# A change to a kernel

A Trainium2 kernel in raw Bass. Each change is traced through the code before it is run; then its result is given, and at the end why.

## The inputs

From the reference program:

~~~python
kernel_name = 'mk_xattn_ffn_d1_seqx_r2_876ec2'
~~~

The reference program's inputs, by name, type and shape:

~~~text
x: float32 [4, 1024, 512]
ctx_1024: float32 [4, 2048, 512]
mask_BxS_bf1: bool [4, 1024]
L0_xattn_W_q: float32 [512, 512]
L0_xattn_W_k: float32 [512, 512]
L0_xattn_W_v: float32 [512, 512]
L0_xattn_W_o: float32 [512, 512]
L0_ffn_rhs: float32 [512, 512]
~~~

## The kernel

This version passes the check below. Parts that the changes do not touch are left out, as marked.

~~~python
import math
from contextlib import ExitStack
import concourse.bass as bass
from concourse import mybir
F32, F32R, BF16, U8, I32 = mybir.dt.float32, mybir.dt.float32r, mybir.dt.bfloat16, mybir.dt.uint8, mybir.dt.int32
ALU, ACT, AX = mybir.AluOpType, mybir.ActivationFunctionType, mybir.AxisListType
B, SQ, SK, D, H = 4, 1024, 2048, 512, 16
DH = D // H
G = 4
P = 128
KC = D // P
QB = 512
KT = SK // P
STEPS = 2 * KT
LAG = 2
RING = 4
CTX_HALF = 256
ROWS = 256
EPS = 1e-5
ROUND = 1.5 * 2 ** 23
CLIP = 50.0
SAFE_NORMS = 0.96 * CLIP * CLIP * DH
CREDIT = 1
THIRDS = 3
BOTH = {
# ... lines 26 to 33 left out
    24: [("N", 2, "q"), ("V", 1, 0, 0)], 25: [("whole", 1), ("V", 1, 0, 1)], 26: [("V", 1, 0, 2), ("bound",)],
    27: [("next_orows",), ("T", 1), ("V", 1, 1, 0)], 28: [("V", 1, 1, 1)], 29: [("V", 1, 1, 2), ("flag",)],
    30: [("F", 1), ("split", 2)],
}
ALONE = {
    0: [("load_raw", 1), ("load_x", 1), ("K", 0, 0)], 1: [("load_raw", 2), ("K", 0, 1)],
    2: [("K", 0, 2), ("stats", 0)], 3: [("K", 0, 3), ("apply", 0)], 4: [("X", 0), ("stats", 1), ("V", 0, 0, 0)],
    5: [("N", 0, "k"), ("apply", 1), ("X", 1)], 6: [("load_x", 2), ("Q", 0)], 7: [("Q", 1)], 8: [("Q", 2)], 9: [("Q", 3)],
    10: [("split", 1), ("V", 0, 1, 0)], 11: [("N", 2, "q")],
    12: [("K", 1, 0)], 13: [("K", 1, 1)], 14: [("K", 1, 2)], 15: [("K", 1, 3)],
    16: [("split", 2), ("V", 1, 0, 0)], 17: [("N", 1, "k"), ("bound",), ("V", 1, 1, 0), ("flag",)],
}
for at, done in tuple(ALONE.items()):
    ALONE[at] = [q for p in done for q in ([p[:-1] + (third,) for third in range(THIRDS)] if p[0] == "V" else [p])]
PIECES = "KVXQOTFN"
SOON = "KQN"
STAGE_C = ("O", "T", "F", "next_orows", "load_xr", "quant", "whole")
DIRECT = (4, 8)
class Segment:
    def __init__(self, a, b, c, prev, more, batches, parts, direct=(), last_a=False):
        self.a, self.b, self.c = a, b, c
        self.prev = prev
        self.last_a = last_a
        self.more = more
        self.batches, self.parts = batches, parts
        self.n = (batches[1] - batches[0]) * (parts[1] - parts[0])
        self.plan = BOTH if b else ALONE
        assert all(kt < KT - RING for kt in direct)
        self.direct = direct
        self.added = [kt for kt in range(KT) if kt not in direct]
        self.adds = len(self.added) - 1
    def at(self, slot):
        return [p for p in self.plan.get(slot, []) if (self.c if p[0] in STAGE_C else self.a)]
    def pieces(self, slot):
        return [p for p in self.at(slot) if p[0] in PIECES]
    def tiles(self):
        out = []
        for slot in range(STEPS):
            for p in self.pieces(slot):
                if p[0] not in "VO" or p[-1] == 0:
                    out.append(p[:-1] if p[0] in "VO" else p)
        return out
    def nth(self, *tile):
        return self.tiles().index(tile) + 1
    def adds_to(self, kt):
        return max(self.added.index(kt), 1) if kt in self.added else None
SEGMENTS = [
# ... lines 81 to 89 left out
    Segment(0, 0, 0, 1, 0, (4, 5), (0, 1)),
]
FIRST_B, FIRST_C = (min(s for s, g in enumerate(SEGMENTS) if on(g)) for on in (lambda g: g.b, lambda g: g.c))
for before, segment in zip(SEGMENTS, SEGMENTS[1:]):
    segment.direct_before = before.direct
    assert segment.n == 1 or not segment.prev or segment.direct == before.direct
COUNTS = {
    "x_loaded": (32, 0, 0), "raw_loaded": (32, 0, 0), "orows_loaded": (0, 0, 32), "xr_loaded": (0, 0, 32),
    "k_loaded0": (0, 64, 0), "k_loaded1": (0, 64, 0), "k_loaded2": (0, 64, 0), "k_loaded3": (0, 64, 0),
    "v_loaded0": (0, 16, 0), "v_loaded1": (0, 16, 0), "v_loaded2": (0, 16, 0), "v_loaded3": (0, 16, 0),
    "q_loaded0": (0, 64, 0), "q_loaded1": (0, 64, 0),
    "hi_stored0": (96, 0, 0), "hi_stored1": (96, 0, 0), "lo_stored0": (96, 0, 0), "lo_stored1": (96, 0, 0),
    "v_stored": (64, 0, 0), "o_stored": (0, 64, 0), "y_stored": (0, 0, 32),
    "bound_gathered": (16, 0, 0),
    "denoms_spread": (0, 32, 0), "recips_stored": (0, 32, 0), "recips_loaded": (0, 32, 0),
    "scores_full": (0, 64, 0), "step_summed": (0, 32, 0), "acc_summed": (0, 2, 0),
    "tile_full": (21, 0, 6),
    "squared": (12, 0, 0),
    "exp_done": (0, 64, 0), "ctx_hi_done": (2, 0, 0), "hi_done": (14, 0, 0), "v_copied": (4, 0, 0), "qT_copied": (0, 0, 2),
    "denoms_copied": (0, 2, 0), "sums_copied": (0, 2, 0),
    "norms_read": (3, 0, 0), "bound_ready": (1, 0, 0), "flag_ready": (1, 0, 0),
    "probs_ready": (0, 64, 0), "add_done": (0, None, 0), "ctx_split": (2, 0, 0), "lo_done": (14, 0, 0), "recips_ready": (0, 2, 0),
    "dve_chain": (7, 0, 14), "var_ready": (2, 0, 2), "xn_ready": (2, 0, 0),
    "x1_done": (0, 0, 2), "rounded": (0, 0, 2), "q8_ready": (0, 0, 2), "y_scaled": (0, 0, 2),
    "rstd_ready": (2, 0, 2), "y_added": (0, 0, 2),
    "attn_normed": (0, 4, 0), "attn_split": (0, 2, 0),
}
class Counter:
    def __init__(self, sems, s, it):
        self.sems, self.it, self.s = sems, it, s
        self.seg = SEGMENTS[s] if s < len(SEGMENTS) else None
    def per(self, name, seg):
        a, b, c = COUNTS[name]
        if name == "add_done":
            b = 4 * seg.adds
        return a * seg.a + b * seg.b + c * seg.c
    def wait_alone(self, eng, name, k):
        self.wait(eng, name, k)
        eng.sem_inc(self.sems["waits_alone"], 1)
    def wait(self, eng, name, k):
        base = CREDIT + sum(self.per(name, g) * g.n for g in SEGMENTS[:self.s]) + k
        if self.seg is None or self.seg.n == 1:
            if base >= 1:
                eng.wait_ge(self.sems[name], base)
            return
        per = self.per(name, self.seg)
        assert base >= 1, (name, k, self.s)
        eng.wait_ge(self.sems[name], self.it * per + base if per else base)
def program(nc, x, ctxT, mask, wqT, wkT, wvT, woT, rhsT, out):
    es = ExitStack()
    with es:
        def sb(name, shape, dt=F32):
            return es.enter_context(nc.sbuf_tensor(name, shape, dt))
        def pb(name, shape, dt=F32):
            return es.enter_context(nc.psum_tensor(name, shape, dt))
        def sem(name):
            return es.enter_context(nc.semaphore(name))
        k_parts = nc.dram_tensor("k_parts", (B * G, 2, P, SK), F32).ap()
        q_parts = nc.dram_tensor("q_parts", (B * G, 2, P, SQ), F32).ap()
        v_parts = nc.dram_tensor("v_parts", (B * G, P, KT, P), F32).ap()
        o_parts = nc.dram_tensor("o_parts", (B * G, 2, P, SQ), F32).ap()
        recip_row = nc.dram_tensor("recip_row", (G, QB), F32).ap()
# ... lines 152 to 163 left out
        q_stack = sb("q_stack", [P, 2, G, QB], F32R)
        v_sb = sb("v_sb", [P, KT, P])
        probs = sb("probs", [P, RING, G, QB])
        acc = sb("acc", [P, G, QB])
        raw = sb("raw", [P, KC, CTX_HALF])
        ctx_hi = sb("ctx_hi", [P, KC, CTX_HALF], F32R)
        ctx_lo = sb("ctx_lo", [P, KC, CTX_HALF], F32R)
        stage_hi = sb("stage_hi", [P, 2, ROWS], F32R)
        stage_lo = sb("stage_lo", [P, 2, ROWS], F32R)
        v_stage = sb("v_stage", [P, D])
        row_hi = sb("row_hi", [P, KC, ROWS], F32R)
        row_lo = sb("row_lo", [P, KC, ROWS], F32R)
        x_in = sb("x_in", [P, D])
# ... lines 177 to 180 left out
        stats = sb("stats", [P, 6])
# ... lines 182 to 195 left out
        head_sum = sb("head_sum", [P, G, H], BF16)
# ... lines 197 to 201 left out
        rhs_raw = acc
        rhs_q8 = [(xr, normed)[c // 2][:, :].bitcast(BF16)[:, c % 2 * D:(c % 2 + 1) * D] for c in range(KC)]
        scale_diag = denoms
        ones_sq = sums[:, 0:P]
        split_alone = k_stack[:, :, :, :].rearrange("p a h t -> p a (h t)")[:, 0, :].rearrange("p (n k t) -> p n k t", n=2, k=KC)
        alone = v_sb[:, :, :].rearrange("p a b -> p (a b)")
        v_squares = v_stage[:, :].bitcast(BF16).rearrange("p (m t) -> p m t", m=KC)
        class Buffers:
            def __init__(self, seg, t):
                self.raw, self.hi, self.lo, self.x_in, self.squares = raw, ctx_hi, ctx_lo, x_in[:, :], v_squares
                if not seg.b:
                    self.squares = alone[:, 3 * D:4 * D].bitcast(BF16).rearrange("p (m t) -> p m t", m=KC)
                    if t == 1:
                        self.raw = alone[:, 0:KC * CTX_HALF].rearrange("p (k t) -> p k t", k=KC)
                        self.hi, self.lo = split_alone[:, 0], split_alone[:, 1]
                        self.x_in = alone[:, 2 * D:3 * D]
        scores = pb("scores", [P, 4, QB])
        wsum = pb("wsum", [P, QB])
# ... lines 220 to 222 left out
        sems = {n: sem(n) for n in names}
# ... lines 224 to 230 left out
        NCONST = 6
        def runs(eng, body, between):
            for s, seg in enumerate(SEGMENTS):
                if s in (FIRST_B, FIRST_C):
                    between(Counter(sems, s, 0))
                if seg.n == 1:
                    body(seg, Counter(sems, s, 0), 0)
                else:
                    with eng.Fori(0, seg.n) as it:
                        body(seg, Counter(sems, s, it), it)
        TAIL = SQ // P
# ... lines 242 to 254 left out
        def load_rows(sp, c):
            for part in range(2):
                sp.dma_start(t_rows[c % 2][part][:, :, :].bitcast(F32),
                             o_parts[(B - 1) * G:B * G, part, :, c * ROWS:(c + 1) * ROWS].rearrange("g p t -> p g t")) \
                    .then_inc(ts[f"rows_loaded{c}"], 16)
        def load_residuals(sp, ct, half):
            if half == 0:
                ct.wait_alone(sp, "step_summed", -LAG)
                ct.wait_alone(sp, "add_done", -1)
            sp.dma_start(t_x[:, half * 4:half * 4 + 4, :], x[first_tile + half * 4:first_tile + half * 4 + 4, :, :].rearrange("t p d -> p t d")) \
                .then_inc(ts[f"x_loaded{half}"], 16)
        def last_rows_sync(sp):
            t_start.wait_alone(sp, "o_stored", 0)
            for c in range(G // 2, G):
                sp.wait_ge(ts["o_full"], 2 * (c - 1))
                load_rows(sp, c)
            for t in range(TAIL):
                sp.wait_ge(ts["y_added"], t + 1)
                sp.dma_start(out[first_tile + t, :, :], t_n[:, t, :]).then_inc(ts["y_stored"], 16)
            sp.wait_ge(ts["y_stored"], 16 * TAIL)
            t_start.wait_alone(sp, "y_stored", 0)
        def last_rows_tensor(pe, three_passes):
            t_start.wait(pe, "exp_done", 0)
            def project(t):
                if t % 2 == 0:
                    pe.wait_ge(ts[f"rows_loaded{t // 2}"], 32)
                if t >= 4:
                    pe.wait_ge(ts["x1_done"], t - 3)
                hi, lo = t_rows[t // 2 % 2]
                rows = slice(t % 2 * P, (t % 2 + 1) * P)
                three_passes(scores[:, t % 4, :], (lambda kc: hi[:, kc, rows], lambda kc: lo[:, kc, rows]),
                             (lambda kc: w_hi["o"][:, kc, :], lambda kc: w_lo["o"][:, kc, :]), None).then_inc(ts["o_full"], 1)
            def transpose(t):
                pe.wait_ge(ts["q8_ready"], t + 1)
                if t >= 2:
                    pe.wait_ge(ts["qT_copied"], t - 1)
                for kc in range(KC):
                    last = nc.tensor.transpose(tile[:, t % 2, 0:QB // 2].bitcast(BF16)[:, kc * P:(kc + 1) * P],
                                               t_q8[:, t, kc * P:(kc + 1) * P], ident_bf[:, :])
                last.then_inc(ts["t_full"], 1)
            def feed_forward(t):
                pe.wait_ge(ts["qT_copied"], t + 1)
                if t >= 2:
                    pe.wait_ge(ts["y_scaled"], t - 1)
                elif t == 0:
                    t_start.wait(pe, "sums_copied", 0)
                for kc in range(KC):
                    last = nc.tensor.matmul((wsum, dsum)[t % 2][:, :], t_qT[:, t, kc, :], rhs_q[:, kc, :],
                                            start=(kc == 0), stop=(kc == KC - 1))
                last.then_inc(ts["f_full"], 1)
# ... lines 305 to 311 left out
            def apply(t):
                act.wait_ge(ts["shifted"], t + 1)
                nc.scalar.activation(t_n[:, t, :], t_x[:, t, :], ACT.Identity, bias=t_var[:, t:t + 1], scale=t_rstd[:, t:t + 1]) \
                    .then_inc(ts["applied"], 1)
            def whole(t):
                act.wait_ge(ts["rounded"], t + 1)
                nc.scalar.activation(t_q8[:, t, :], t_n[:, t, :], ACT.Copy, bias=-ROUND).then_inc(ts["q8_ready"], 1)
            def copy(t):
                act.wait_ge(ts["t_full"], t + 1)
                nc.scalar.copy(t_qT[:, t, :, :], tile[:, t % 2, 0:QB // 2].bitcast(BF16).rearrange("p (k t) -> p k t", k=KC)) \
                    .then_inc(ts["qT_copied"], 1)
# ... lines 323 to 328 left out
            def link(ins):
                nonlocal chain
                chain += 1
                ins.then_inc(ts["chain"], 1)
                dve.wait_ge(ts["chain"], chain)
            def residual(t):
                dve.wait_ge(ts[f"x_loaded{t // 4}"], 16)
                dve.wait_ge(ts["o_full"], t + 1)
                nc.vector.scalar_tensor_tensor(t_x[:, t, :], scores[:, t % 4, :], mask_f[:, first_tile + t:first_tile + t + 1],
                                               t_x[:, t, :], ALU.mult, ALU.add).then_inc(ts["x1_done"], 1)
                dve.wait_ge(ts["x1_done"], t + 1)
                link(nc.vector.bn_stats(t_stats[:, t, :], t_x[:, t, :]))
                link(nc.vector.bn_aggr(t_mean_var[:, t, :], t_stats[:, t, :]))
                nc.vector.tensor_scalar(t_var[:, t:t + 1], t_mean_var[:, t, 1:2], EPS, None, ALU.add).then_inc(ts["var_ready"], 1)
            def shift(t):
                dve.wait_ge(ts["rstd_ready"], t + 1)
                nc.vector.tensor_scalar(t_var[:, t:t + 1], t_rstd[:, t:t + 1], t_mean_var[:, t, 0:1], -1.0, ALU.mult, ALU.mult) \
                    .then_inc(ts["shifted"], 1)
            def quantise(t):
                dve.wait_ge(ts["applied"], t + 1)
                link(nc.vector.tensor_reduce(t_amax[:, t:t + 1], t_n[:, t, :], AX.X, ALU.max, apply_absolute_value=True))
                link(nc.vector.tensor_scalar(t_scale[:, t:t + 1], t_amax[:, t:t + 1], 1e-12, 1.0 / 127.0, ALU.max, ALU.mult))
                link(nc.vector.reciprocal(t_inv[:, t:t + 1], t_scale[:, t:t + 1]))
                nc.vector.tensor_scalar(t_n[:, t, :], t_n[:, t, :], t_inv[:, t:t + 1], ROUND, ALU.mult, ALU.add).then_inc(ts["rounded"], 1)
            def scale(t):
                dve.wait_ge(ts["f_full"], t + 1)
                nc.vector.scalar_tensor_tensor(t_n[:, t, :], (wsum, dsum)[t % 2][:, :], t_scale[:, t:t + 1], rhs_scale[:, :],
                                               ALU.mult, ALU.mult).then_inc(ts["y_scaled"], 1)
# ... lines 357 to 365 left out
            def power(t):
                pool.wait_ge(ts["var_ready"], t + 1)
                nc.gpsimd.tensor_tensor(t_rstd[:, t:t + 1], t_var[:, t:t + 1], minus_half[:, :], ALU.pow).then_inc(ts["rstd_ready"], 1)
            def add(t):
                pool.wait_ge(ts["y_scaled"], t + 1)
                nc.gpsimd.tensor_tensor(t_n[:, t, :], t_n[:, t, :], t_x[:, t, :], ALU.add).then_inc(ts["y_added"], 1)
# ... lines 372 to 379 left out
        def _(sp):
# ... lines 381 to 386 left out
            def load_last():
                sp.dma_start(rhs_raw[:, :, :], rhsT).then_inc(rhs_loaded, 16)
                sp.dma_start(mask_u8[:, :], mask).then_inc(mask_loaded, 16)
            def load_k(c, j, quarter):
                src = k_parts[bass.ds(j, 1), :, :, quarter * 4 * P:(quarter + 1) * 4 * P]
                for part in range(2):
                    for twice in range(2):
                        at = 64 * twice + 32 * part
                        sp.dma_start(k_stack[at:at + DH, quarter, :, :].bitcast(F32),
                                     src[:, part].rearrange("o (h d) t -> d (o h) t", d=DH)).then_inc(sems[f"k_loaded{quarter}"], 16)
            def load_v(j, quarter):
                sp.dma_start(v_sb[:, 4 * quarter:4 * quarter + 4, :],
                             v_parts[bass.ds(j, 1), :, 4 * quarter:4 * quarter + 4, :].rearrange("o p t n -> p (o t) n")) \
                    .then_inc(sems[f"v_loaded{quarter}"], 16)
            def load_q(j, qb):
                src = q_parts[bass.ds(j, 1), :, :, qb * QB:(qb + 1) * QB]
                for r in range(4):
                    sp.dma_start(q_stack[DH * r:DH * r + DH, qb, :, :].bitcast(F32),
                                 src[:, r // 2].rearrange("o (h d) t -> d (o h) t", d=DH)).then_inc(sems[f"q_loaded{qb}"], 16)
            def load_raw(dst, rows, half):
                sp.dma_start(dst, ctxT[bass.ds(rows, 1), :, :, half * CTX_HALF:(half + 1) * CTX_HALF].rearrange("o p k t -> p (o k) t")) \
                    .then_inc(sems["raw_loaded"], 16)
            def load_orows(b, c):
                for part, dst in ((0, row_hi), (1, row_lo)):
                    sp.dma_start(dst[:, :, :].bitcast(F32),
                                 o_parts[bass.ds((b - 1) * G, G), part, :, bass.ds(c * ROWS, ROWS)].rearrange("g p t -> p g t")) \
                        .then_inc(sems["orows_loaded"], 16)
            def iteration(seg, ct, b, c):
                j = b * G + c
                seen_hi = seen = stage = 0
                n_tile = {"V": 0}
                for slot in range(STEPS):
                    for p in seg.at(slot):
                        kind, t = p[0], p[-1]
                        if kind == "load_raw" and not (t == 2 and seg.last_a):
                            ct.wait_alone(sp, "ctx_split", t if seg.b else t - 1)
                            load_raw(Buffers(seg, t).raw[:, :, :], j + G + t // 2, t % 2)
                        elif kind == "next_orows":
# ... lines 425 to 437 left out
                            sp.dma_start(safe_row[:, :], safe[:, :]).then_inc(sems["bound_gathered"], 16)
                        elif kind == "load_x" and not (t == 2 and seg.last_a):
                            ct.wait_alone(sp, "tile_full", seg.nth("X", t - 1) if seg.b else 0 if t == 1 else seg.nth("X", 0))
                            sp.dma_start(Buffers(seg, t).x_in, x[bass.ds((j + G) * 2 + t, 1), :, :].rearrange("o p d -> p (o d)")) \
                                .then_inc(sems["x_loaded"], 16)
                    if slot == 0 and seg.b:
                        for n in ("hi_stored0", "hi_stored1", "lo_stored0", "lo_stored1", "v_stored"):
                            ct.wait_alone(sp, n, 0)
                        ct.wait_alone(sp, "scores_full", 0)
                        load_k(ct, j, 3)
                        load_q(j, 1)
                    if slot == 2 and seg.b:
                        ct.wait_alone(sp, "step_summed", 0)
# ... lines 451 to 462 left out
                    for first, k, on in ((0, 0, seg.prev), (KT, 1, seg.b)):
# ... lines 464 to 470 left out
                        if slot == first + 5:
                            ct.wait_alone(sp, "recips_ready", k)
                            sp.dma_start(recip_row.rearrange("h (a j) -> (h a) j", j=G * QB // P), recip_c[:, :]).then_inc(sems["recips_stored"], 16)
                        if slot == first + 6:
# ... lines 475 to 483 left out
                                    .then_inc(sems["o_stored"], 16)
                    for p in seg.pieces(slot):
                        kind = p[0]
                        if kind in "KQX":
                            seen_hi += 1
                        if kind in "KQ":
                            s = stage % 2
                            if kind == "K":
                                m, dst, width, at = p[2], k_parts, CTX_HALF, c * 2 * CTX_HALF + p[1] * CTX_HALF
                            else:
                                m, dst, width, at = p[1], q_parts, ROWS, c * ROWS
                            for part, ready, src, n in ((0, "hi_done", stage_hi, f"hi_stored{s}"), (1, "lo_done", stage_lo, f"lo_stored{s}")):
                                ct.wait_alone(sp, ready, seen_hi)
                                sp.dma_start(dst[bass.ds((b + 1) * G + m, 1), part, :, bass.ds(at, width)].rearrange("o p t -> (o p) t"),
                                             src[:, s, :].bitcast(F32)).then_inc(sems[n], 16)
                            stage += 1
                        if kind == "V" and p[3] == THIRDS - 1:
                            n_tile["V"] += 1
                            ct.wait_alone(sp, "v_copied", n_tile["V"])
                            sp.dma_start(v_parts[bass.ds((b + 1) * G, G), :, bass.ds(c * 4 + p[1] * 2 + p[2], 1), :].rearrange("g p o n -> p g (o n)"),
                                         v_stage[:, :].rearrange("p (g n) -> p g n", g=G)).then_inc(sems["v_stored"], 16)
                        if kind == "F":
                            ct.wait_alone(sp, "y_added", p[1] + 1)
                            sp.dma_start(out[bass.ds((j - G) * 2 + p[1], 1), :, :].rearrange("o p d -> p (o d)"), normed[:, :]) \
                                .then_inc(sems["y_stored"], 16)
            for s, seg in enumerate(SEGMENTS):
                if s == 0:
                    load_last()
                if s == len(SEGMENTS) - 1:
                    load_residuals(sp, Counter(sems, s, 0), 0)
                if s == FIRST_B:
                    first = Counter(sems, s, 0)
                    for n in ("hi_stored0", "hi_stored1", "lo_stored0", "lo_stored1", "v_stored"):
                        first.wait_alone(sp, n, 0)
                    for quarter in range(3):
                        load_k(first, 0, quarter)
                        if quarter == 0:
                            load_q(0, 0)
                        load_v(0, quarter)
# ... lines 523 to 539 left out
        def _(pe):
            pe.wait_ge(const_made, NCONST)
            pe.wait_ge(w_done, 3)
            def three_passes(dst, stat, mov, third):
                (sh, sl), (mh, ml) = stat, mov
                todo = [(kc, s, m) for kc in range(KC) for s, m in ((sh, mh), (sl, mh), (sh, ml))]
                size = len(todo) // THIRDS
                lo, hi = (0, len(todo)) if third is None else (third * size, (third + 1) * size)
                for n in range(lo, hi):
                    kc, s, m = todo[n]
                    last = nc.tensor.matmul(dst, s(kc), m(kc), start=(n == 0), stop=(n == len(todo) - 1))
                return last
            def body(seg, ct, it):
# ... lines 553 to 576 left out
                def scores_of(n):
                    qb, kt = divmod(n, KT)
                    if kt == 0:
                        ct.wait(pe, f"q_loaded{qb}", 64)
                    if qb == 0 and kt % 4 == 0:
                        ct.wait(pe, f"k_loaded{kt // 4}", 64)
                    for pair in range(2):
                        ct.wait(pe, "exp_done", 2 * n + pair - 1)
                        for h in (2 * pair, 2 * pair + 1):
                            last = nc.tensor.matmul(scores[:, h, :], k_stack[:, kt // 4, h, (kt % 4) * P:(kt % 4 + 1) * P],
                                                    q_stack[:, qb, h, :], start=True, stop=True)
                        last.then_inc(sems["scores_full"], 1)
# ... lines 589 to 609 left out
                for slot in range(STEPS):
                    if seg.b:
                        scores_of(slot)
                    for p in seg.pieces(slot):
# ... lines 614 to 626 left out
                        if kind == "K":
                            _, hf, m = p
                            ct.wait(pe, "ctx_split", hf + 1)
                            cols = slice(m * P, (m + 1) * P)
                            last = three_passes(tile[:, bank, 0:CTX_HALF],
                                                (lambda kc: w_hi["k"][:, kc, cols], lambda kc: w_lo["k"][:, kc, cols]),
                                                (lambda kc: ctx.hi[:, kc, :], lambda kc: ctx.lo[:, kc, :]), third)
                        elif kind == "V":
                            _, hf, t_, _h = p
                            ct.wait(pe, "ctx_split", hf + 1)
                            rows = slice(t_ * P, (t_ + 1) * P)
                            last = three_passes(tile[:, bank, :],
# ... lines 639 to 644 left out
                        elif kind == "Q":
                            m = p[1]
                            ct.wait(pe, "lo_done", lo_x1[0])
                            cols = slice(m * P, (m + 1) * P)
                            last = three_passes(tile[:, bank, 0:ROWS],
# ... lines 650 to 660 left out
                                last = nc.tensor.transpose(tile[:, bank, 0:QB // 2].bitcast(BF16)[:, kc * P:(kc + 1) * P],
                                                           q8[:, kc * P:(kc + 1) * P], ident_bf[:, :])
                        elif kind == "N":
                            sq += KC
                            ct.wait(pe, "squared", sq)
                            for m in range(KC):
                                last = nc.tensor.matmul(tile[0:H, bank, 0:ROWS], head_sum[:, m, :], ctx.squares[:, m, :],
                                                        start=(m == 0), stop=(m == KC - 1))
                        else:
                            ct.wait(pe, "qT_copied", p[1] + 1)
                            for kc in range(KC):
                                last = nc.tensor.matmul(tile[:, bank, :], qT[:, kc, :], rhs_q[:, kc, :],
                                                        start=(kc == 0), stop=(kc == KC - 1))
                        if full:
                            last.then_inc(sems["tile_full"], 1)
                    if seg.prev and slot < LAG or seg.b and slot >= LAG:
                        sums_of(slot - LAG)
            def between(ct):
                if ct.s == FIRST_B:
                    pe.wait_ge(diag_ready, KC)
                    for c in range(KC):
                        last = nc.tensor.matmul(scores[:, 0, c * P:(c + 1) * P], ones_sq, scale_diag[:, c * P:(c + 1) * P],
                                                start=True, stop=True)
                    last.then_inc(scale_full, 1)
                    pe.wait_ge(scale_copied, 1)
                    return
                for n in ("v_copied", "lo_done", "norms_read"):
                    ct.wait(pe, n, 0)
                for c in range(KC):
# ... lines 690 to 692 left out
                    for kc in range(KC):
                        last = nc.tensor.transpose(tile[:, c % 2, 0:QB // 2].bitcast(BF16)[:, kc * P:(kc + 1) * P],
                                                   rhs_q8[c][:, kc * P:(kc + 1) * P], ident_bf[:, :])
                    last.then_inc(rhs_tiles, 1)
                pe.wait_ge(rhs_copied, KC)
                pe.wait_ge(w_done, 4)
# ... lines 699 to 701 left out
        def _(act):
            def weight_hi(i, w):
                act.wait_ge(w_loaded[w], 16)
                nc.scalar.copy(w_hi[w][:, :, :], probs[:, i, :, :]).then_inc(w_hi_done, 1)
            start = Counter(sems, 0, 0)
            weight_hi(0, "k")
            start.wait(act, "raw_loaded", 16)
            nc.scalar.copy(ctx_hi[:, :, :], raw[:, :, :]).then_inc(sems["ctx_hi_done"], 1)
            weight_hi(1, "v")
            weight_hi(2, "q")
            def between(ct):
                if ct.s == FIRST_B:
                    weight_hi(3, "o")
                    act.wait_ge(scale_full, 1)
                    nc.scalar.copy(rhs_scale[:, :], scores[:, 0, :]).then_inc(scale_copied, 1)
                    return
                for c in range(KC):
                    act.wait_ge(rhs_tiles, c + 1)
                    nc.scalar.copy(rhs_q[:, :, c * P:(c + 1) * P],
                                   tile[:, c % 2, 0:QB // 2].bitcast(BF16).rearrange("p (k n) -> p k n", k=KC)).then_inc(rhs_copied, 1)
            def body(seg, ct, it):
                full = hi = v = t = stage = 0
                for slot in range(STEPS):
                    if seg.b:
                        kt = slot % KT
                        for pair in range(2):
                            ct.wait(act, "scores_full", 2 * slot + pair + 1)
                            if pair == 0 and (seg.prev or slot >= RING):
                                old = slot - RING
                                ct.wait(act, "step_summed", old + 1)
                                oq, ok = divmod(old % STEPS, KT)
                                if ok in seg.added:
                                    ct.wait(act, "add_done", 2 * (seg.adds * (2 * (old // STEPS) + oq) + seg.adds_to(ok)))
                            nc.scalar.activation(probs[:, slot % RING, 2 * pair:2 * pair + 2, :], scores[:, 2 * pair:2 * pair + 2, :],
                                                 ACT.Exp, scale=1.0 / math.sqrt(DH)).then_inc(sems["exp_done"], 1)
                    for p in seg.at(slot):
                        kind = p[0]
                        if kind == "split" and not (p[1] == 2 and seg.last_a):
                            hf = p[1]
                            ct.wait(act, "raw_loaded", 16 * (hf + 1))
                            if seg.b:
                                ct.wait(act, "tile_full", seg.nth("V", hf - 1, 1))
                            else:
                                ct.wait(act, "tile_full", seg.nth("V", 0, 1) if hf == 2 else 0)
                            buffers = Buffers(seg, hf)
                            nc.scalar.copy(buffers.hi[:, :, :], buffers.raw[:, :, :]).then_inc(sems["ctx_hi_done"], 1)
                        if kind == "whole":
                            ct.wait(act, "rounded", p[1] + 1)
                            nc.scalar.activation(q8[:, :], normed[:, :], ACT.Copy, bias=-ROUND).then_inc(sems["q8_ready"], 1)
                        if kind not in PIECES or kind in "VO" and p[-1] < THIRDS - 1:
                            continue
                        full += 1
                        bank = (full - 1) % 2
                        if kind in "KXQVT":
                            ct.wait(act, "tile_full", full)
                        if kind in "KQ":
                            s, u = stage % 2, stage // 2
                            ct.wait(act, f"hi_stored{s}", 16 * u)
                            ct.wait(act, "lo_done", max(hi - 1, 0))
                            nc.scalar.copy(stage_hi[:, s, :], tile[:, bank, 0:ROWS]).then_inc(sems["hi_done"], 1)
                            if seg.b:
                                ct.wait(act, "v_stored", 16 * v)
                            ct.wait(act, "hi_done", hi + 1)
                            nc.scalar.activation(Buffers(seg, 0).squares[:, p[-1], :], stage_hi[:, s, :].bitcast(F32), ACT.Square).then_inc(sems["squared"], 1)
                            stage += 1
                            hi += 1
                        elif kind == "X":
                            ct.wait(act, "tile_full", seg.nth("O", p[1]) if seg.c else 0)
                            nc.scalar.copy(row_hi[:, :, p[1] * P:(p[1] + 1) * P],
                                           tile[:, bank, :].rearrange("p (k t) -> p k t", k=KC)).then_inc(sems["hi_done"], 1)
                            hi += 1
                        elif kind == "V":
                            ct.wait(act, "v_stored", 16 * v)
                            nc.scalar.copy(v_stage[:, :], tile[:, bank, :]).then_inc(sems["v_copied"], 1)
                            v += 1
                        elif kind == "T":
                            nc.scalar.copy(qT[:, :, :], tile[:, bank, 0:QB // 2].bitcast(BF16).rearrange("p (k t) -> p k t", k=KC)) \
                                .then_inc(sems["qT_copied"], 1)
                    for first, k, on in ((0, 0, seg.prev), (KT, 1, seg.b)):
                        if on and slot == first + 1:
                            ct.wait(act, "acc_summed", k)
                            ct.wait(act, "attn_normed", 2 * (k - 1))
                            nc.scalar.copy(denoms[:, :], dsum[:, :]).then_inc(sems["denoms_copied"], 1)
                            ct.wait(act, "o_stored", 32 * (k - 1))
                            nc.scalar.copy(sums[:, :], wsum[:, :]).then_inc(sems["sums_copied"], 1)
            runs(act, body, between)
            last_rows_scalar(act)
        @block.vector
        def _(dve):
            chain = [0]
            def link(ins):
                chain[0] += 1
                ins.then_inc(rhs_chain, 1)
                dve.wait_ge(rhs_chain, chain[0])
# ... lines 796 to 803 left out
            def weight_lo(i, w):
                dve.wait_ge(w_hi_done, i + 1)
                nc.vector.tensor_tensor(w_lo[w][:, :, :], probs[:, i, :, :], w_hi[w][:, :, :].bitcast(F32), ALU.subtract).then_inc(w_done, 1)
            start = Counter(sems, 0, 0)
            weight_lo(0, "k")
            start.wait(dve, "ctx_hi_done", 1)
            nc.vector.tensor_tensor(ctx_lo[:, :, :], raw[:, :, :], ctx_hi[:, :, :].bitcast(F32), ALU.subtract).then_inc(sems["ctx_split"], 1)
# ... lines 811 to 830 left out
            def iteration(seg, ct, it, clip):
                links = adds = lo = stage = var = 0
                i_c = it + sum(g.n for g in SEGMENTS[:ct.s] if g.c)
                def link2(ins):
                    nonlocal links
                    links += 1
                    ins.then_inc(sems["dve_chain"], 1)
                    ct.wait(dve, "dve_chain", links)
                def layer_stats(src, u):
                    nonlocal var
                    link2(nc.vector.bn_stats(stats[:, :], src))
                    dve.sem_inc(sems["waits_alone"], 1)
                    link2(nc.vector.bn_aggr(mean_var[:, u, :], stats[:, :]))
                    ct.wait(dve, "rstd_ready", var)
                    nc.vector.tensor_scalar(var_eps[:, u:u + 1], mean_var[:, u, 1:2], EPS, None, ALU.add).then_inc(sems["var_ready"], 1)
                    var += 1
                lo_exp, hi_exp = math.exp(-CLIP), math.exp(CLIP)
                def row_work(p):
# ... lines 849 to 851 left out
                    if kind == "split" and not (t == 2 and seg.last_a):
                        ct.wait(dve, "ctx_hi_done", t + 1)
                        nc.vector.tensor_tensor(own.lo[:, :, :], own.raw[:, :, :], own.hi[:, :, :].bitcast(F32), ALU.subtract) \
                            .then_inc(sems["ctx_split"], 1)
                    elif kind == "stats":
                        ct.wait(dve, "x_loaded", 16 * (t + 1))
# ... lines 858 to 876 left out
                            .then_inc(sems["rounded"], 1)
                    if kind not in PIECES or kind in "VO" and p[-1] < THIRDS - 1:
                        return
                    full = seg.nth(*(p[:-1] if kind in "VO" else p))
                    bank = (full - 1) % 2
                    if kind in "KQ":
                        s, u = stage % 2, stage // 2
                        ct.wait(dve, "hi_done", lo + 1)
                        ct.wait(dve, f"lo_stored{s}", 16 * u)
                        nc.vector.tensor_tensor(stage_lo[:, s, :], tile[:, bank, 0:ROWS], stage_hi[:, s, :].bitcast(F32), ALU.subtract) \
                            .then_inc(sems["lo_done"], 1)
                        stage += 1
                        lo += 1
                    elif kind == "X":
                        ct.wait(dve, "hi_done", lo + 1)
                        cols = slice(t * P, (t + 1) * P)
                        nc.vector.tensor_tensor(row_lo[:, :, cols], tile[:, bank, :].rearrange("p (k t) -> p k t", k=KC),
                                                row_hi[:, :, cols].bitcast(F32), ALU.subtract).then_inc(sems["lo_done"], 1)
                        lo += 1
                    elif kind == "O":
# ... lines 897 to 903 left out
                    elif kind == "N":
                        ct.wait(dve, "tile_full", full)
                        nc.vector.tensor_reduce(norm[:, :], tile[0:H, bank, 0:ROWS], AX.X, ALU.max).then_inc(sems["norms_read"], 1)
                        ct.wait(dve, "norms_read", t + 1 if seg.b else (1, 3, 2)[t])
                        col = slice(0, 1) if p[2] == "k" else slice(1, 2)
# ... lines 909 to 913 left out
                for slot in range(STEPS):
# ... lines 915 to 918 left out
                    if seg.b:
                        qb, kt = divmod(slot, KT)
                        for pair in range(2):
# ... lines 922 to 924 left out
                            if clip:
                                nc.vector.tensor_scalar(now, now, hi_exp, lo_exp, ALU.min, ALU.max).then_inc(sems["probs_ready"], 1)
                                ct.wait(dve, "probs_ready", 2 * slot + pair + 1)
                            else:
                                dve.sem_inc(sems["probs_ready"], 1)
# ... lines 930 to 940 left out
                                nc.vector.tensor_tensor(acc[:, heads, :], other, now, ALU.add).then_inc(sems["add_done"], 1)
# ... lines 942 to 945 left out
                            nc.vector.reciprocal(recip_c[:, :], den_c[:, :]).then_inc(sems["recips_ready"], 1)
# ... lines 947 to 951 left out
            def body(seg, ct, it):
                if not seg.b:
                    iteration(seg, ct, it, False)
                    return
                ct.wait_alone(dve, "flag_ready", 0)
                is_safe = dve.value_load(all_safe[0:1, 0:1], min_val=0, max_val=1)
                with dve.If(is_safe == 0):
                    iteration(seg, ct, it, True)
                with dve.Else():
                    iteration(seg, ct, it, False)
# ... lines 962 to 972 left out
            def normalise(ct, k):
                ct.wait(pool, "recips_loaded", 16 * k)
                ct.wait(pool, "sums_copied", k)
                nc.gpsimd.tensor_tensor(o_hi[:, :], sums[:, :], denoms[:, :], ALU.mult).then_inc(sems["attn_normed"], 1)
                nc.gpsimd.tensor_tensor(sums[:, :], sums[:, :], denoms[:, :], ALU.mult).then_inc(sems["attn_normed"], 1)
                ct.wait(pool, "attn_normed", 2 * k)
                nc.gpsimd.tensor_tensor(sums[:, :], sums[:, :], o_hi[:, :].bitcast(F32), ALU.subtract).then_inc(sems["attn_split"], 1)
            def body(seg, ct, it):
                var = 0
                def power(u):
                    nonlocal var
                    var += 1
                    ct.wait(pool, "var_ready", var)
                    nc.gpsimd.tensor_tensor(rstd[:, u:u + 1], var_eps[:, u:u + 1], minus_half[:, :], ALU.pow).then_inc(sems["rstd_ready"], 1)
# ... lines 987 to 998 left out
def kernel(**inputs):
# ... lines 1000 to 1002 left out
    def chunks(w):
        return np.ascontiguousarray(w.reshape(KC, P, D).transpose(1, 0, 2))
    ctx = np.asarray(inputs["ctx_1024"])
# ... lines 1006 to 1014 left out
    args = {n: nc.dram_tensor(n, a.shape, mybir.dt.from_np(a.dtype), kind="ExternalInput").ap() for n, a in arrays.items()}
    y = nc.dram_tensor("y", (B * SQ // P, P, D), F32, kind="ExternalOutput").ap()
# ... lines 1017 to 1020 left out
~~~

## The check

Each version is built for the chip and then run in the instruction-level simulator with its race detector on. The run must end, and the outputs must be finite and agree with the reference within bounds. A version can fail by a data race, a semaphore race, a deadlock, NaN or inf, wrong values, a read of memory that it has not written, or a refusal by the build. The simulator fills memory that was never written with NaN and refuses most reads of bytes that still belong to an earlier tile. The race detector takes semaphore waits and drains, with what follows from them, as order. Queue order serves between TensorE's matmuls and transposes, except in the row-tile case below; on another engine it does not order a compute instruction's write after an earlier compute instruction's read, whatever the distance. It also counts as data races, when nothing orders them, two engines on one PSUM bank and 32-partition quadrant, reads included; two matmuls from different row tiles of one tiling mode into one bank and quadrant; and two Pool instructions in which different Q7 cores both read or both write the same 16 partitions, the cores being counted from each operand's start partition. A wait on an engine's compute instruction covers its earlier compute instructions. Most reads of SBUF or PSUM bytes last written under another tensor's name are refused, padding included.

## Change 1, to the kernel above

~~~diff
--- before.py
+++ after.py
@@ -37,18 +37,18 @@
 }
 ALONE = {
     0: [("load_raw", 1), ("load_x", 1), ("K", 0, 0)], 1: [("load_raw", 2), ("K", 0, 1)],
-    2: [("K", 0, 2), ("stats", 0)], 3: [("K", 0, 3), ("apply", 0)], 4: [("X", 0), ("stats", 1), ("V", 0, 0, 0)],
-    5: [("N", 0, "k"), ("apply", 1), ("X", 1)], 6: [("load_x", 2), ("Q", 0)], 7: [("Q", 1)], 8: [("Q", 2)], 9: [("Q", 3)],
-    10: [("split", 1), ("V", 0, 1, 0)], 11: [("N", 2, "q")],
-    12: [("K", 1, 0)], 13: [("K", 1, 1)], 14: [("K", 1, 2)], 15: [("K", 1, 3)],
-    16: [("split", 2), ("V", 1, 0, 0)], 17: [("N", 1, "k"), ("bound",), ("V", 1, 1, 0), ("flag",)],
+    2: [("K", 0, 2), ("stats", 0)], 3: [("K", 0, 3), ("apply", 0)],
+    4: [("X", 0), ("stats", 1), ("apply", 1), ("V", 0, 0, 0)], 5: [("X", 1), ("N", 0, "k"), ("split", 1), ("V", 0, 1, 0)],
+    6: [("load_x", 2), ("Q", 0)], 7: [("Q", 1)], 8: [("Q", 2)], 9: [("Q", 3)],
+    10: [("K", 1, 0)], 11: [("N", 2, "q"), ("K", 1, 1)], 12: [("K", 1, 2)], 13: [("K", 1, 3)],
+    14: [("split", 2), ("V", 1, 0, 0)], 15: [("N", 1, "k"), ("bound",), ("V", 1, 1, 0), ("flag",)],
 }
 for at, done in tuple(ALONE.items()):
     ALONE[at] = [q for p in done for q in ([p[:-1] + (third,) for third in range(THIRDS)] if p[0] == "V" else [p])]
 PIECES = "KVXQOTFN"
 SOON = "KQN"
 STAGE_C = ("O", "T", "F", "next_orows", "load_xr", "quant", "whole")
-DIRECT = (4, 8)
+DIRECT = (3, 8)
 class Segment:
     def __init__(self, a, b, c, prev, more, batches, parts, direct=(), last_a=False):
         self.a, self.b, self.c = a, b, c
@@ -205,12 +205,17 @@
         ones_sq = sums[:, 0:P]
         split_alone = k_stack[:, :, :, :].rearrange("p a h t -> p a (h t)")[:, 0, :].rearrange("p (n k t) -> p n k t", n=2, k=KC)
         alone = v_sb[:, :, :].rearrange("p a b -> p (a b)")
-        v_squares = v_stage[:, :].bitcast(BF16).rearrange("p (m t) -> p m t", m=KC)
+        stages_alone = q_stack[:, 1, :, :].rearrange("p h t -> p (h t)").rearrange("p (n s t) -> p n s t", n=2, s=4)
+        def stage_of(seg, n):
+            hi, lo, bufs = (stage_hi, stage_lo, 2) if seg.b else (stages_alone[:, 0], stages_alone[:, 1], 4)
+            return hi[:, n % bufs, :], lo[:, n % bufs, :], max(n // 2 - bufs // 2 + 1, 0)
+        def squares_of(seg, n):
+            at = v_stage[:, :] if seg.b else alone[:, 3 * D:4 * D] if n == 0 else probs[:, 0, n, :]
+            return at.bitcast(BF16).rearrange("p (m t) -> p m t", m=KC)
         class Buffers:
             def __init__(self, seg, t):
-                self.raw, self.hi, self.lo, self.x_in, self.squares = raw, ctx_hi, ctx_lo, x_in[:, :], v_squares
+                self.raw, self.hi, self.lo, self.x_in = raw, ctx_hi, ctx_lo, x_in[:, :]
                 if not seg.b:
-                    self.squares = alone[:, 3 * D:4 * D].bitcast(BF16).rearrange("p (m t) -> p m t", m=KC)
                     if t == 1:
                         self.raw = alone[:, 0:KC * CTX_HALF].rearrange("p (k t) -> p k t", k=KC)
                         self.hi, self.lo = split_alone[:, 0], split_alone[:, 1]
@@ -492,10 +497,11 @@
                                 m, dst, width, at = p[2], k_parts, CTX_HALF, c * 2 * CTX_HALF + p[1] * CTX_HALF
                             else:
                                 m, dst, width, at = p[1], q_parts, ROWS, c * ROWS
-                            for part, ready, src, n in ((0, "hi_done", stage_hi, f"hi_stored{s}"), (1, "lo_done", stage_lo, f"lo_stored{s}")):
+                            hi, lo, _ = stage_of(seg, stage)
+                            for part, ready, src, n in ((0, "hi_done", hi, f"hi_stored{s}"), (1, "lo_done", lo, f"lo_stored{s}")):
                                 ct.wait_alone(sp, ready, seen_hi)
                                 sp.dma_start(dst[bass.ds((b + 1) * G + m, 1), part, :, bass.ds(at, width)].rearrange("o p t -> (o p) t"),
-                                             src[:, s, :].bitcast(F32)).then_inc(sems[n], 16)
+                                             src.bitcast(F32)).then_inc(sems[n], 16)
                             stage += 1
                         if kind == "V" and p[3] == THIRDS - 1:
                             n_tile["V"] += 1
@@ -664,7 +670,7 @@
                             sq += KC
                             ct.wait(pe, "squared", sq)
                             for m in range(KC):
-                                last = nc.tensor.matmul(tile[0:H, bank, 0:ROWS], head_sum[:, m, :], ctx.squares[:, m, :],
+                                last = nc.tensor.matmul(tile[0:H, bank, 0:ROWS], head_sum[:, m, :], squares_of(seg, p[1])[:, m, :],
                                                         start=(m == 0), stop=(m == KC - 1))
                         else:
                             ct.wait(pe, "qT_copied", p[1] + 1)
@@ -755,14 +761,14 @@
                         if kind in "KXQVT":
                             ct.wait(act, "tile_full", full)
                         if kind in "KQ":
-                            s, u = stage % 2, stage // 2
-                            ct.wait(act, f"hi_stored{s}", 16 * u)
+                            to, _, stored = stage_of(seg, stage)
+                            ct.wait(act, f"hi_stored{stage % 2}", 16 * stored)
                             ct.wait(act, "lo_done", max(hi - 1, 0))
-                            nc.scalar.copy(stage_hi[:, s, :], tile[:, bank, 0:ROWS]).then_inc(sems["hi_done"], 1)
+                            nc.scalar.copy(to, tile[:, bank, 0:ROWS]).then_inc(sems["hi_done"], 1)
                             if seg.b:
                                 ct.wait(act, "v_stored", 16 * v)
                             ct.wait(act, "hi_done", hi + 1)
-                            nc.scalar.activation(Buffers(seg, 0).squares[:, p[-1], :], stage_hi[:, s, :].bitcast(F32), ACT.Square).then_inc(sems["squared"], 1)
+                            nc.scalar.activation(squares_of(seg, p[1] if kind == "K" else 2)[:, p[-1], :], to.bitcast(F32), ACT.Square).then_inc(sems["squared"], 1)
                             stage += 1
                             hi += 1
                         elif kind == "X":
@@ -880,10 +886,10 @@
                     full = seg.nth(*(p[:-1] if kind in "VO" else p))
                     bank = (full - 1) % 2
                     if kind in "KQ":
-                        s, u = stage % 2, stage // 2
+                        staged_hi, to, stored = stage_of(seg, stage)
                         ct.wait(dve, "hi_done", lo + 1)
-                        ct.wait(dve, f"lo_stored{s}", 16 * u)
-                        nc.vector.tensor_tensor(stage_lo[:, s, :], tile[:, bank, 0:ROWS], stage_hi[:, s, :].bitcast(F32), ALU.subtract) \
+                        ct.wait(dve, f"lo_stored{stage % 2}", 16 * stored)
+                        nc.vector.tensor_tensor(to, tile[:, bank, 0:ROWS], staged_hi.bitcast(F32), ALU.subtract) \
                             .then_inc(sems["lo_done"], 1)
                         stage += 1
                         lo += 1
~~~

### Trace

1. The hunks.
   - `ALONE`: X1 now precedes N0k, and `split 1` and V01 move from slot 10 to 5. K1x moves to slots 10-13, V10 to 14, N1k/V11 to 15, `apply 1` to slot 4; N2q stays in 11. `DIRECT` goes from (4, 8) to (3, 8).
   - `stage_of`: four hi and four lo stages in `q_stack[:, 1]` for segments without b; `stored` count changed. `squares_of`: `alone[3D:4D]`, `probs[:,0,1]`, `probs[:,0,2]`. `Buffers.squares` is removed.
   - SP stores, PE "N", ACT and DVE "KQ" branches take those views; semaphores are `hi_stored*`, `lo_stored*`.

2. New tile order: K00-K03 are 1-4, X0 5, V00 6, X1 7, N0k 8, V01 9, Q0-Q3 10-13, K10 14, N2q 15, K11-K13 16-18, V10 19, N1k 20, V11 21. `tile_full` stays at 21, the hi count at 14, `squared` at 12, V at 4, N at 3. All agree with `COUNTS`. The last two tiles are still N1k and V11, so the bank carry into the next trip is as before.

3. Shapes. `q_stack[:, 1]` is 4×512 = 2048 elements = 2·4·256. `stages_alone[:, 0]` is [P,4,256], and `hi[:, n % 4, :]` is [P,256], matching `tile[:, bank, 0:ROWS]`. The squares take 512 F32 = 1024 BF16 = 4·256. No allocation grows. All are SBUF views; dtype F32R equals that of the old stages.

4. Does `stored` protect a reused stage? Stage n overwrites that of n-4. On parity n%2 that store has ordinal n//2-2, so n//2-1 stores are needed; the formula gives max(n//2 - 2 + 1, 0). n=0..3 give 0, meaning every store of the previous trip through the base (6 per parity × 16 = 96). n=4 gives 1, n=11 gives 4. With b, bufs=2 yields n//2, the old value. Counts hold.

5. Can the wait be met by mixed increments? Stage 2 no longer waits for stage 0's store, so two DMAs on `hi_stored0` may be in flight when stage 4 waits for 16. The Trainium skill's DMA page warns that a shared semaphore can fill from both. Does the check see it? In this same plan `load_raw 1` waits `ctx_split` 0 and `load_raw 2` waits `ctx_split` 1, which the prologue split already meets in trip 0. Both loads can therefore be in flight at once on `raw_loaded`, and `split 1` later waits 16·2. That pattern is in the version that passes, from the same SP queue. This is evidence about the detector, not a proof of safety on silicon; the suspicion remains as a residual risk.

6. Other readers of a reused stage. DVE's read of hi n is covered by ACT's `lo_done` wait, hi-1. ACT's square of stage n is covered at stage n+1 by `ct.wait(act, "hi_done", hi + 1)`, a wait on a later ACT instruction. The lo stage is guarded by `lo_stored`.

7. Who else holds `q_stack[:, 1]`? `load_q(j, 1)` in a b segment's slot 0 first waits all `hi_stored*`, `lo_stored*` and `v_stored` at 0. V11's store follows `v_copied`, which ACT raises after K13's square, so even that last read is covered. `load_q(0, 0)` touches only `[:, 0]`. Uses in left-out setup lines cannot be seen.

8. Squares in `probs[:, 0]`. Those bytes held the raw k weight, read by `weight_hi(0)` and `weight_lo(0)`. The first square there is Q0's, after `tile_full` 10; PE started only after `w_done` 3, which covers both reads. Closed. K uses p[1]=0 or 1, Q uses 2, and N reads p[1]: N0→0, N2→2, N1→1. All four m slices are written before the `squared` waits 4, 8, 12.

9. N2q now stands behind K10. K10's square raises `squared` to 9, but it goes to `probs[:,0,1]`, so it does not overwrite what N2q reads. Each buffer's next trip write follows a `tile_full` of that trip, hence PE's earlier N. The first exp into `probs[:,0]` waits `scores_full`, after N1k on the PE queue. `alone[3D:4D]` is quarter 3 of `v_sb`; `load_v` for quarter 3 lies in left-out lines.

10. `split 2` in slot 14 waits `nth("V",0,1)` = 9. Every reader of half 0 is in tiles 1-6 and 9, so the overwrite of `ctx_hi` is safe. `split 1` in slot 5 waits `tile_full` 0, the whole previous trip, then K10 waits `ctx_split` 2. That holds.

11. Could slot 5 lock up? `SOON` may make DVE take N0k before X1; the lines are left out. In that order DVE waits `tile_full` 8. X1 needs X0's lo (slot 4) and apply 1 (slot 4), and N0k needs V00's copy, which ACT makes before X1. Neither needs X1's lo, so PE reaches 8, then DVE does X1, then V01 gets its bank. In the printed order it also goes through. V01's copy waits one V store, which SP issues in slot 4. Slot 11: N2q needs Q3's lo, K11 needs K10's; both are earlier.

12. `apply 1` behind X0 and `stats 1` in slot 4 keeps stats before apply and X0 before apply 1. Its body is left out. `lo_x1` should remain 6, since K00-K03, X0, X1 still come first. `norms_read` order (1,3,2) still fits 0, 2, 1.

13. `DIRECT` (3, 8): 3 < 12 satisfies the assert, `adds` is still 13, and the first add is still kt 1. For kt 3 ACT skips `add_done` and rests on `step_summed`, as for any direct tile. The direct sum runs at slot 5 of a half, after ACT's copy of `denoms` in slot 1; `sums_of` itself is left out.

14. Names. ACT's `to, _, stored` leaves its `hi` counter alone, DVE's `staged_hi` leaves `lo` alone, and SP's `hi, lo` shadow no counter shown. No printed use of `Buffers.squares` remains.

15. Weighing: no certain fault appears. The riskiest new access is ACT's write of stage 4 over stage 0, closed by `hi_stored{stage % 2}` at 16·`stored` subject to the shared-semaphore doubt of step 5. If that were flagged it would be a semaphore or data race; the overlapping `raw_loaded` loads suggest the detector accepts it. The forecast is a pass.

Verdict before the run: it passes the check (chance of passing: 73 in 100).

### Result

The version failed with a semaphore race.

~~~text
SemaphoreRace: Activation (I-9488) waits for semaphore $114 hi_stored0 >= 49, which can be met by SP (I-261) (incremented it to 49) and also by SP (I-293) (incremented it to 65): on hardware the wait may pass after either.
~~~

## Trying a fix

Step 5 named it: at stage 8 `stored` is 3, so Activation waits for 1 + 48 = 49 on `hi_stored0`; I-261 gives 49, uncounted I-293 65. Each stage needs its own semaphore. `split 1`, moved earlier, may have the same slip on `raw_loaded`, so the patch counts both loads there.

~~~diff
--- before.py
+++ after.py
@@ -208,6 +208,8 @@
         stages_alone = q_stack[:, 1, :, :].rearrange("p h t -> p (h t)").rearrange("p (n s t) -> p n s t", n=2, s=4)
         def stage_of(seg, n):
-            hi, lo, bufs = (stage_hi, stage_lo, 2) if seg.b else (stages_alone[:, 0], stages_alone[:, 1], 4)
-            return hi[:, n % bufs, :], lo[:, n % bufs, :], max(n // 2 - bufs // 2 + 1, 0)
+            if seg.b:
+                return stage_hi[:, n % 2, :], stage_lo[:, n % 2, :], f"hi_stored{n % 2}", f"lo_stored{n % 2}", 16 * (n // 2)
+            both = ("hi_stored0", "hi_stored1", "lo_stored0", "lo_stored1")[n % 4]
+            return stages_alone[:, 0][:, n % 4, :], stages_alone[:, 1][:, n % 4, :], both, both, 32 * (n // 4)
         def squares_of(seg, n):
             at = v_stage[:, :] if seg.b else alone[:, 3 * D:4 * D] if n == 0 else probs[:, 0, n, :]
@@ -498,6 +500,6 @@
                             else:
                                 m, dst, width, at = p[1], q_parts, ROWS, c * ROWS
-                            hi, lo, _ = stage_of(seg, stage)
-                            for part, ready, src, n in ((0, "hi_done", hi, f"hi_stored{s}"), (1, "lo_done", lo, f"lo_stored{s}")):
+                            hi, lo, hi_sem, lo_sem, _ = stage_of(seg, stage)
+                            for part, ready, src, n in ((0, "hi_done", hi, hi_sem), (1, "lo_done", lo, lo_sem)):
                                 ct.wait_alone(sp, ready, seen_hi)
                                 sp.dma_start(dst[bass.ds((b + 1) * G + m, 1), part, :, bass.ds(at, width)].rearrange("o p t -> (o p) t"),
@@ -745,5 +747,5 @@
                         if kind == "split" and not (p[1] == 2 and seg.last_a):
                             hf = p[1]
-                            ct.wait(act, "raw_loaded", 16 * (hf + 1))
+                            ct.wait(act, "raw_loaded", 16 * (hf + 1 if seg.b or seg.last_a else 3))
                             if seg.b:
                                 ct.wait(act, "tile_full", seg.nth("V", hf - 1, 1))
@@ -762,6 +764,6 @@
                             ct.wait(act, "tile_full", full)
                         if kind in "KQ":
-                            to, _, stored = stage_of(seg, stage)
-                            ct.wait(act, f"hi_stored{stage % 2}", 16 * stored)
+                            to, _, hi_sem, _, stored = stage_of(seg, stage)
+                            ct.wait(act, hi_sem, stored)
                             ct.wait(act, "lo_done", max(hi - 1, 0))
                             nc.scalar.copy(to, tile[:, bank, 0:ROWS]).then_inc(sems["hi_done"], 1)
@@ -887,7 +889,7 @@
                     bank = (full - 1) % 2
                     if kind in "KQ":
-                        staged_hi, to, stored = stage_of(seg, stage)
+                        staged_hi, to, _, lo_sem, stored = stage_of(seg, stage)
                         ct.wait(dve, "hi_done", lo + 1)
-                        ct.wait(dve, f"lo_stored{stage % 2}", 16 * stored)
+                        ct.wait(dve, lo_sem, stored)
                         nc.vector.tensor_tensor(to, tile[:, bank, 0:ROWS], staged_hi.bitcast(F32), ALU.subtract) \
                             .then_inc(sems["lo_done"], 1)
~~~

Without b, both stores of a stage raise one semaphore: three uses of 32 keep 96 per trip in `COUNTS`. The next store there follows `hi_done`, hence Activation's wait for all earlier ones, so the vector wait is safe too. `split 1` waits for both raw loads, neither of which needs it, so no deadlock arises. Left-out readers of these semaphores and a hidden fault in the moved pieces remain the risks; a pass is likelier. Chance of passing: 77 in 100.

The patched version passed the check.

The run confirms that counting each stage's stores apart satisfies the check; the patched version was not run on a chip. The patch cures the fault and keeps four stages, but ties each `hi` reuse to the `lo` store too, and `split 1` to both raw loads. That hunk had no run alone. "Each stage needs its own semaphore" is too strong: 16·(n//2) would do, giving up depth. `x_loaded` merits the same look, where `load_x 1` may overlap the load `stats 0` counts.

## Why change 1 failed

The message's rule decides the case, and the Trainium skill's DMA page supports it: two DMAs in flight on one semaphore can fill a threshold together. The passing kernel waited 16·(n//2), so each copy waited for every earlier store on its semaphore, and `hi_done` kept its own store behind that wait. On a chip, ACT could overwrite stage 4 while its store still reads it (not run).

The trace in hindsight. Step 5 went wrong. It raised exactly this hazard and cited the page's warning, then discounted it because of the `raw_loaded` loads: "This is evidence about the detector, not a proof of safety". An unreported pair elsewhere was taken as showing that the detector accepts two DMAs in flight; why that pair went unreported is not settled by what is printed. Step 15 leaned on it again. In the patched version `split 1` counts both of those loads, but no run shows that the check required it.

Step 4 closed with "Counts hold". The counts are right, but it checked only that enough stores were numbered, and not that every later store on the same semaphore was held behind the wait. Comparing the removed `16 * u` with `16 * stored` for stage 6 (48 against 32) shows that the guard which kept one store in flight per semaphore is gone. Step 6's "The lo stage is guarded by `lo_stored`" fails for the same reason, and so does the forecast that closes step 15.

To carry over. When a change deepens a ring of DMA-stored buffers, check for each wait that every increment it does not count is ordered after the wait, or after the increments that it does count. A completion semaphore for each slot, or a wait that counts every store that may be in flight, can give that; an uncounted increment ordered after neither can meet the wait too early, unless the waiting engine already knows that the counted ones have landed.
